# A change to a kernel

A Trainium2 kernel in raw Bass. Each change is traced through the code before it is run; then its result is given, and at the end why.

## The inputs

The reference program's inputs, by name, type and shape:

~~~text
x: float32 [1, 256, 512]
ctx_512: float32 [1, 4096, 128]
L0_xattn_Wq: float32 [2048, 512]
L0_xattn_w_kc_q: float32 [16, 128, 384]
L0_xattn_w_kc_kv: float32 [16, 128, 128]
L0_xattn_W_qr: float32 [16, 384, 64]
L0_xattn_W_kr: float32 [16, 128, 64]
L0_xattn_Wo: float32 [512, 2048]
L0_attn_Wqa: float32 [512, 128]
L0_attn_Wqb: float32 [128, 1536]
L0_attn_Wkva: float32 [512, 192]
L0_attn_Wkvb: float32 [128, 1024]
L0_attn_Wo: float32 [512, 512]
L0_ffn_router_w: float32 [32, 512]
L0_ffn_e_bias: float32 [32]
L0_ffn_W_gate: float32 [32, 512, 256]
L0_ffn_W_up: float32 [32, 512, 256]
L0_ffn_W_down: float32 [32, 256, 512]
L0_ffn_shared_gate: float32 [512, 512]
L0_ffn_shared_up: float32 [512, 512]
L0_ffn_shared_down: float32 [512, 512]
~~~

## The kernel

This version passes the check below. Parts that the changes do not touch are left out, as marked.

~~~python
from contextlib import ExitStack
import numpy as np
import concourse.bass as bass
from concourse import mybir
F32 = mybir.dt.float32
BF16 = mybir.dt.bfloat16
ACT = mybir.ActivationFunctionType
ALU = mybir.AluOpType
AX = mybir.AxisListType
P = 128
T = 256
TT = T // P
D = 512
DC = D // P
HALVES = [slice(0, D // 2), slice(D // 2, D)]
L = 4096
LT = L // P
H = 16
NPAIR = H // 2
K = 128
CQ = 384
R = 64
GROUP = 4
SLOTS = 2 * LT // GROUP
HALF = SLOTS // 2
VW = 2 * K + 1
CW = K + 1
NH2 = 16
PE2, NOPE = 64, 32
QW = PE2 + NOPE
V2 = 32
VC = V2 + 1
EARLY_HEADS = 12
E = 32
FI = 256
FC = FI // P
CAP = 10
SLOT = 32
GE = P // SLOT
NG = E // GE
W_GU = DC * 2 * FI
W_EXP = W_GU + FC * D
END_PARTS = [slice(W_GU, W_GU + D), slice(W_GU + D, W_GU + D + D // 2), slice(W_GU + D + D // 2, W_EXP)]
RING = 13
RING_LOW, RING_MID = 8, 11
TRIOS = (NG + 2) // 3
QK_BUFS, SM_BUFS, LAT_BUFS = 4, 5, 4
OUT_STEPS = H - LAT_BUFS
SH_FREES = 3
PIECED = GE
ENDING = RING + 4 * GE
XPW = E * CAP + SLOT - CAP
ROW_PARTS = [slice(0, 15), slice(15, E)]
ROUTE_GROUPS, TOP_GROUPS, TOP_EXPERTS, ROUTE_SCALE = 8, 3, 4, 2.5
NEG = -3.0e38
FILL = 3.0e38
FAR = 1000.0
EPS = 1e-5
C_ID, C_MASK, C_EARLY, C_ONES, C_IOTA, C_COS, C_SIN = 0, 128, 512, 640, 768, 784, 1040
C_END = 1296
W_PAIR = 2 * D + (CQ // P) * 2 * K + (CQ // P) * 2 * R
CHUNKS = L // 512
MAXIMA = CHUNKS * TT
def plan(first, after):
    keys = [(1, c, c if first else 2 * c - 4) for c in range(0 if first else 2, CHUNKS)]
    keys += [(2, c, SLOTS - 4 + c) for c in range(2)] if after else []
    at = [2, 3, 4, 4, 5, 6, 6, 7, 8, 8, 9, 10, 10, 11, 12, 13] if first else [None, None, *range(BIAS_SLOT)]
    maxima = [(1, m, slot) for m, slot in enumerate(at) if slot is not None]
    maxima += [(2, m, BIAS_SLOT + m) for m in range(2)] if after else []
    copies = [(d, c, slot if slot % 2 or first else slot + 1) for d, c, slot in keys]
    return [[[(d, n) for d, n, slot in what if slot == s] for what in (keys, maxima, copies)] for s in range(SLOTS)]
BIAS_SLOT = SLOTS - 2
ENTRY, STEADY, LAST_BUT_ONE, LAST = plan(True, True), plan(False, True), plan(False, False), [[[], [], []]] * SLOTS
def parts_of(todo, s):
    last = todo is LAST and s == SLOTS - 1
    return [slice(0, 512), slice(512, 1024)] if last else [slice(0, 1024)]
def order(text):
    steps = []
    for step in text.split():
        what = step.rstrip("0123456789")
        steps.append((what, int(step[len(what):])))
    return steps
PE_BEFORE = order("b0 a0 x0 x1 q0 b1 rope0 a1 b2 q1 a2 k0 rope1 b3 q2 rope2 a3 b4 k1 m0 q3 rope3 m1 k2 a4 m2 b5 k3 m3 m4 q4 a5 m5 k4 b6 m6 "
                  "m7 q5 m8 k5 m9 a6 k6 m10 b7 m11 m12 q6 k7 m13 a7 m14 m15 q7")
ACT_BEFORE = order("b0 std0 std1 a0 x0 x1 wkr0 q0 v0 b1 rope0 a1 b2 v1 q1 a2 k0 rope1 v2 b3 q2 rope2 a3 v3 k1 b4 q3 rope3 k2 a4 b5 k3 q4 a5 "
                   "k4 b6 q5 k5 a6 k6 b7 q6 k7 a7 q7")
DVE_BEFORE = order("rows0 q0 rows1 rope0 rows2 q1 k0 rope1 rows3 q2 rope2 m0 k1 q3 m1 rope3 k2 m2 m3 k3 m4 q4 m5 k4 m6 m7 m8 q5 k5 m9 m10 k6 "
                   "m11 m12 q6 m13 k7 m14 m15 q7")
PAIR_BUFS = 6
WARM_START, WARM_HEADS, WARM_TILE, WARM_LAST, WARM_CHOICE, WARM_ROWS = 9, 3, 2, 3, 3, 4
def expert(k):
    trio, r = k // GE // 3, k // GE % 3
    each = min(3, NG - 3 * trio)
    return 12 * trio + each * (k % GE) + r
def gate_up_loaded(k):
    pieces = {RING - 1: 2, **{i: DC for i in range(RING, RING + PIECED)}}
    return 16 * sum(pieces.get(i, 1) for i in range(k % RING, k + 1, RING))
def wait(eng, sem, value):
    if isinstance(value, int) and value <= 0:
        return
    eng.wait_ge(sem, value)
def wait_apart(eng, sem, value, passed):
    if not isinstance(value, int):
        eng.wait_ge(sem, value)
        eng.sem_inc(passed, 1)
    else:
        wait(eng, sem, value)
def layer(nc, a, out):
    with ExitStack() as ctx:
        def sb(name, shape, dt=F32):
            return ctx.enter_context(nc.sbuf_tensor(name, shape, dt))
        def ps(name, cols):
            return ctx.enter_context(nc.psum_tensor(name, [P, cols], F32))
        def sem(name):
            return ctx.enter_context(nc.semaphore(name))
        top = [0]
        arena = sb("arena", [P, 53200])
        def cut(cols, at=None):
            o = top[0] if at is None else at
            if at is None:
                top[0] += cols
            return arena[:, o:o + cols]
# ... lines 123 to 210 left out
        psO = [ps(f"psO{i}", 512) for i in range(2)]
        psM = ps("psM", 1024)
        psA = [psM[:, 0:512], psM[:, 512:1024]]
        psE = [psS[0][:, 0:512], psS[0][:, 512:1024]]
        psF = [psS[1][:, 0:512], psS[1][:, 512:1024]]
        sh_bank = [psF[0], psO[0], psO[1], psO[0]]
        psC = psO[0][:, 0:TT * CW].rearrange("p (s w) -> p s w", s=TT)
        def maxima_bank(q, m):
            return psS[0] if isinstance(q, int) and q == 0 and m > 2 and m % 2 else psM
        x2_banks = [[(psO[0], slice(0, D))], [(psO[1], HALVES[0]), (psF[0], HALVES[1])]]
        def values_bank(h, st):
            bank, n = (psO[st], h) if h < EARLY_HEADS else (psE[st], h - EARLY_HEADS)
            return bank[:, VC * n:VC * n + VC]
        def turned_bank(h):
            return psA[1 if h == NH2 - 1 else 0][:, 0:3 * P]
        ld_x, ld_const, ld_wkr, ld_first_wq = (sem(n) for n in ("ld_x", "ld_const", "ld_wkr", "ld_first_wq"))
        ld_ctx = [sem(f"ld_ctx{i}") for i in range(4)]
        ld_pair = [sem(f"ld_pair{i}") for i in range(PAIR_BUFS)]
        ld_out = sem("ld_out")
        dve_step = sem("dve_step")
        fill_done = sem("fill_done")
        ln_var, ln_std, ln_xn, ln_tr, ln_T = (sem(n) for n in ("ln_var", "ln_std", "ln_xn", "ln_tr", "ln_T"))
        rot_done, kr_done, vhi_done, vlo_done, krT_done, kthi_done, ktlo_done = (
            sem(n) for n in ("rot_done", "kr_done", "vhi_done", "vlo_done", "krT_done", "kthi_done", "ktlo_done"))
        ones_done, wkr_split = sem("ones_done"), sem("wkr_split")
        b_mm, b_copied, a_mm, a_copied, q_mm, qhi_done, qlo_done = (
            sem(n) for n in ("b_mm", "b_copied", "a_mm", "a_copied", "q_mm", "qhi_done", "qlo_done"))
        s_scores, s_phi, s_pf, s_hi, s_pv, s_out = (
            sem(n) for n in ("s_scores", "s_phi", "s_pf", "s_hi", "s_pv", "s_out"))
        s_plo = [sem(n) for n in ("s_plo_even", "s_plo_odd")]
        s_kmm, s_khi, s_kfree, s_mmm, s_mfree = (sem(n) for n in ("s_kmm", "s_khi", "s_kfree", "s_mmm", "s_mfree"))
        s_mx, s_negm, s_tmm, s_bias, s_rsum = (sem(n) for n in ("s_mx", "s_negm", "s_tmm", "s_bias", "s_rsum"))
        k_copied = [[sem(f"k_copied{j}{half}") for half in range(2)] for j in range(2)]
        q_copied = [sem(f"q_copied{j}") for j in range(2)]
        qmax_copied, next_copied = sem("qmax_copied"), sem("next_copied")
        ctx_done = sem("ctx_done")
        ct_mm, ct_copied, lat_mm, lat_copied, o1_mm = (
            sem(n) for n in ("ct_mm", "ct_copied", "lat_mm", "lat_copied", "o1_mm"))
        stored = sem("stored")
        ld_wa, ld_wo2, ld_qb, ld_kvb, ld_route = (
            sem(n) for n in ("ld_wa", "ld_wo2", "ld_qb", "ld_kvb", "ld_route"))
        qa_mm, qa_copied, kpe_mm, kpe_done, kpe_spread, qk_copied, v_mm, v_copied = (
            sem(n) for n in ("qa_mm", "qa_copied", "kpe_mm", "kpe_done", "kpe_spread", "qk_copied", "v_mm", "v_copied"))
        nope_mm, q2_turned, kpe_turned, v_ones = sem("nope_mm"), sem("q2_turned"), sem("kpe_turned"), sem("v_ones")
        q2_mm, q2_done, s2_mm, s2_max, s2_exp, pT_mm, pT_copied, o2_mm, o2_done, back_mm, back_copied, x2_mm = (
            sem(n) for n in ("q2_mm", "q2_done", "s2_mm", "s2_max", "s2_exp", "pT_mm", "pT_copied", "o2_mm", "o2_done",
                             "back_mm", "back_copied", "x2_mm"))
        ld_shared = [sem(f"ld_shared{i}") for i in range(2)]
        ld_gu = [sem(f"ld_gu{i}") for i in range(RING)]
        ld_down = [sem(f"ld_down{i}") for i in range(RING)]
        ld_end_down = [sem(f"ld_end_down{i}") for i in range(len(END_PARTS))]
        gu_part = sem("gu_part")
        cleared, logit_mm, sig_exp, sel_done, pos_mm, oh_done, ow_done, xp_mm, xp_copied = (
            sem(n) for n in ("cleared", "logit_mm", "sig_exp", "sel_done", "pos_mm", "oh_done", "ow_done", "xp_mm",
                             "xp_copied"))
        sh_mm, sh_silu, sh_done, gu_mm, gu_silu, hid_done, hT_mm, hT_copied, y_mm, y_copied, comb_mm, x3_done = (
            sem(n) for n in ("sh_mm", "sh_silu", "sh_done", "gu_mm", "gu_silu", "hid_done", "hT_mm", "hT_copied",
                             "y_mm", "y_copied", "comb_mm", "x3_done"))
        sp_passed, pool_passed = sem("sp_passed"), sem("pool_passed")
        block = ctx.enter_context(nc.Block())
        @block.sync
        def _(sp):
            def load_pair(n):
                if n >= PAIR_BUFS:
                    sp.wait_ge(a_mm, n - PAIR_BUFS + 1)
                sp.dma_start(w_pair[:, n % PAIR_BUFS, :], a["w_pair"][n]).then_inc(ld_pair[n % PAIR_BUFS], 16)
            def load_context(n):
                t = slice(8 * n, 8 * n + 8)
                sp.dma_start(ctx_in[:, t, :], a["ctx"][:, t, :]).then_inc(ld_ctx[n], 16)
                sp.dma_start(rope[:, t], a["rope"][:, t]).then_inc(ld_ctx[n], 16)
# ... lines 281 to 293 left out
            def copy_keys(q):
                def keys_of(j, half):
                    src, c = slice(R * j, R * j + R), slice(L // 2 * half, L // 2 * (half + 1))
                    wait_apart(sp, s_kfree, q * CHUNKS + CHUNKS // 2 * (half + 1), sp_passed)
                    wait_apart(sp, s_scores, (q - 1) * SLOTS + HALF * j + HALF // 2 * (half + 1), sp_passed)
                    sp.dma_start(k1[0:R, j, c], k_hi[src, c]).then_inc(k_copied[j][half], 16)
                    sp.dma_start(k1[R:2 * R, j, c], k_lo[src, c]).then_inc(k_copied[j][half], 16)
                    sp.dma_start(k2[0:R, j, c], k_hi[src, c]).then_inc(k_copied[j][half], 16)
                def queries_of(j):
                    wait_apart(sp, s_scores, (q - 1) * SLOTS + HALF * (j + 1), sp_passed)
                    src = slice(R * j, R * j + R)
                    for to, of in ((q1[0:R], q_hi), (q1[R:2 * R], q_hi), (q2[0:R], q_lo)):
                        sp.dma_start(to[:, j, :], of[src, bass.ds(q, 1), :].rearrange("p a s -> p (a s)")).then_inc(q_copied[j], 16)
# ... lines 307 to 331 left out
            def load_expert(k, part, done):
                sp.dma_start(ring[k % RING][:, part], a["w_exp"][expert(k)][:, part]).then_inc(done[k % RING], 16)
            gate_up, down = slice(0, W_GU), slice(W_GU, W_EXP)
            def load_whole(k):
                load_expert(k, gate_up, ld_gu)
                load_expert(k, down, ld_down)
# ... lines 338 to 348 left out
            def new(g):
                return range(RING + GE * g, min(RING + GE * (g + 1), E))
            def load_group(g, part, freed, done):
                sp.wait_ge(freed, g + 1)
                for k in new(g):
                    load_expert(k, part, done)
            quarters = [slice(2 * FI * c, 2 * FI * (c + 1)) for c in range(DC)]
            sp.wait_ge(sh_mm, 1)
            load_expert(RING - 1, slice(0, W_GU // 2), ld_gu)
            for c in range(DC - 1):
                sp.wait_ge(gu_part, c + 1)
                for k in new(0):
                    load_expert(k, quarters[c], ld_gu)
            load_group(0, quarters[DC - 1], gu_mm, ld_gu)
            load_group(1, gate_up, gu_mm, ld_gu)
            load_group(0, down, y_mm, ld_down)
            sp.wait_ge(sh_mm, SH_FREES)
            load_expert(RING - 1, slice(W_GU // 2, W_GU), ld_gu)
            load_expert(RING - 1, down, ld_down)
            load_group(1, down, y_mm, ld_down)
            last = (E - RING) // GE
            for g in range(2, last - 1):
                load_group(g, gate_up, gu_mm, ld_gu)
                load_group(g, down, y_mm, ld_down)
            load_group(last - 1, gate_up, gu_mm, ld_gu)
            load_group(last, gate_up, gu_mm, ld_gu)
            load_group(last - 1, down, y_mm, ld_down)
            sp.wait_ge(y_mm, last + 1)
            for i, part in enumerate(END_PARTS):
                for k in new(last):
                    sp.dma_start(ring[k % RING][:, part], a["w_exp"][expert(k)][:, part]).then_inc(ld_end_down[i], 16)
            for n in range(2):
                half = slice(D // 2 * n, D // 2 * (n + 1))
                sp.wait_ge(x3_done, n + 1)
                sp.dma_start(out.rearrange("a (s p) d -> p (a s) d", p=P)[:, :, half], x[:, :, half]).then_inc(stored, 16)
            sp.wait_ge(stored, 2 * 16)
        @block.gpsimd
        def _(pool):
            pool.wait_ge(wkr_split, 1)
            nc.gpsimd.tensor_tensor(wkr_lo, wkr_in, wkr_hi, ALU.subtract).then_inc(wkr_split, 1)
            pool.wait_ge(wkr_split, 2)
            def bring(q):
                wait_apart(pool, s_mmm, q * MAXIMA, pool_passed)
                nc.gpsimd.tensor_copy(q_max, q_hi[:, bass.ds(q, 1), :].rearrange("p a s -> p (a s)")).then_inc(qmax_copied, 1)
                nc.gpsimd.tensor_copy(wkr_now[:, 0, :], wkr_hi[:, bass.ds(q * P, P)]).then_inc(qmax_copied, 1)
                nc.gpsimd.tensor_copy(wkr_now[:, 1, :], wkr_lo[:, bass.ds(q * P, P)]).then_inc(qmax_copied, 1)
            def bring_next(q):
                if not (isinstance(q, int) and q == 2):
                    wait_apart(pool, s_mmm, (q - 1) * MAXIMA + 2, pool_passed)
                nc.gpsimd.tensor_copy(q_max_next, q_hi[:, bass.ds(q, 1), :].rearrange("p a s -> p (a s)")).then_inc(next_copied, 1)
                nc.gpsimd.tensor_copy(wkr_next[:, 0, :], wkr_hi[:, bass.ds(q * P, P)]).then_inc(next_copied, 1)
                nc.gpsimd.tensor_copy(wkr_next[:, 1, :], wkr_lo[:, bass.ds(q * P, P)]).then_inc(next_copied, 1)
            def low_part(p, s):
                wait_apart(pool, s_pf, p * SLOTS + s + 1, pool_passed)
                wait_apart(pool, s_pv, p * SLOTS + s - 1, pool_passed)
                nc.gpsimd.tensor_tensor(p_lo[:, s % 2, :], p_f[:, s % 2, :], p_hi[:, s % 2, :], ALU.subtract).then_inc(s_plo[0], 1)
            pool.wait_ge(qhi_done, 1)
            bring(0)
            pool.wait_ge(kr_done, 4)
            for n in range(4):
                t = slice(8 * n, 8 * n + 8)
                pool.wait_ge(vhi_done, n + 1)
                nc.gpsimd.tensor_tensor(vx[:, t, K + 1:VW], ctx_in[:, t, :], vx[:, t, 0:K], ALU.subtract).then_inc(vlo_done, 1)
# ... lines 412 to 416 left out
            def normalise(h):
                o = ctx_all[:, :, bass.ds(h, 1), :].rearrange("p s a d -> p (s a) d")
                wait_apart(pool, s_rsum, h + 1, pool_passed)
                nc.gpsimd.tensor_tensor(o, raw[:, :, 0:K], rsum.unsqueeze(2).to_broadcast([P, TT, K]), ALU.mult).then_inc(ctx_done, 1)
            pool.wait_ge(qhi_done, NPAIR)
            bring(1)
            def body(p, after=True):
                for s in range(0, SLOTS, 2):
                    if not (isinstance(p, int) and p == NPAIR - 1):
                        low_part(p, s)
                    if s == 0 and not (isinstance(p, int) and p == 0):
                        normalise(p * 2 - 1)
                    if s == HALF:
                        normalise(p * 2)
                    if after and s == 4:
                        bring_next(p + 2)
                    if after and s == BIAS_SLOT - 2:
                        bring(p + 2)
# ... lines 435 to 455 left out
        def _(act):
            def root(n, s):
                m = mv.rearrange("p (s c) -> p s c", c=4)
                act.wait_ge(ln_var, TT * (n - 1) + s + 1)
                nc.scalar.activation(m[:, s, 2:3], m[:, s, 1:2], ACT.Sqrt).then_inc(ln_std, 1)
            def turned_x(n, s):
                act.wait_ge(ln_tr, TT * (n - 1) + s + 1)
                nc.scalar.copy(xnT[:, :, P * s:P * s + P], psE[s].rearrange("p (c s) -> p c s", c=DC)).then_inc(ln_T, 1)
            def std(n):
                for s in range(TT):
                    root(n, s)
                    turned_x(n, s)
            def values_high(n):
                act.wait_ge(kr_done, n + 1)
                nc.scalar.copy(vx[:, 8 * n:8 * n + 8, 0:K], ctx_in[:, 8 * n:8 * n + 8, :]).then_inc(vhi_done, 1)
            def rope_high(n):
                act.wait_ge(krT_done, n + 1)
                nc.scalar.copy(kt_hi[:, 1024 * n:1024 * n + 1024], psS[0][:, :]).then_inc(kthi_done, 1)
            def query(what, n):
                if what == "b":
                    act.wait_ge(b_mm, n + 1)
                    wait(act, a_mm, n - 1)
                    nc.scalar.copy(b_sb[:, n % 2, :], psF[0][:, 0:2 * R]).then_inc(b_copied, 1)
                elif what == "a":
                    act.wait_ge(a_mm, n + 1)
                    wait(act, q_mm, n - 1)
                    nc.scalar.copy(a_sb[:, n % 2, :], psO[0][:, :]).then_inc(a_copied, 1)
                else:
                    act.wait_ge(q_mm, n + 1)
                    nc.scalar.copy(q_hi[:, n, :], psF[1][:, 0:T]).then_inc(qhi_done, 1)
            def keys_high(q, c):
                act.wait_ge(s_kmm, q * CHUNKS + c + 1)
                if c % (CHUNKS // 2) == 0:
                    wait(act, k_copied[0][c // (CHUNKS // 2)], q * 48)
                    wait(act, k_copied[1][c // (CHUNKS // 2)], q * 48)
                nc.scalar.copy(k_hi[:, 512 * c:512 * c + 512], psO[1][:, :]).then_inc(s_khi, 1)
            def body(p, todo):
                for s in range(SLOTS):
                    t = p * SLOTS + s
                    act.wait_ge(s_scores, t + 1)
                    wait(act, s_hi, t - 1)
                    wait(act, s_plo[s % 2], p * HALF + s // 2)
                    nc.scalar.activation(p_hi[:, s % 2, :], psS[s % 2][:, :], ACT.Exp).then_inc(s_phi, 1)
                    for part in parts_of(todo, s):
                        nc.scalar.activation(p_f[:, s % 2, part], psS[s % 2][:, part], ACT.Exp).then_inc(s_pf, 1)
                    for d, c in todo[s][2]:
                        keys_high(p + d, c)
            for what, n in ACT_BEFORE:
# ... lines 504 to 507 left out
                elif what == "wkr":
                    act.wait_ge(ld_wkr, 16)
                    nc.scalar.copy(wkr_hi, wkr_in).then_inc(wkr_split, 1)
                elif what == "v":
                    values_high(n)
# ... lines 513 to 523 left out
            for h in range(H):
                act.wait_ge(ct_mm, h + 1)
                wait(act, lat_mm, h - 1)
                nc.scalar.copy(ctxT[:, h % 2, :], psS[0][:, 512 * (h % 2):512 * (h % 2) + T]).then_inc(ct_copied, 1)
            std(2)
            act.wait_ge(qa_mm, 1)
            nc.scalar.copy(qa, psA[0][:, 0:T]).then_inc(qa_copied, 1)
            act.wait_ge(qa_mm, 2)
            nc.scalar.copy(ckv, psA[1][:, 0:T]).then_inc(qa_copied, 1)
            def nope_part(h):
                act.wait_ge(nope_mm, h // 4 + 1)
                wait(act, s2_mm, h - QK_BUFS + 1)
                nc.scalar.copy(qk[PE2:QW, h % QK_BUFS, :], psA[1][NOPE * (h % 4):NOPE * (h % 4 + 1), :]).then_inc(qk_copied, 1)
            def exps(h):
                m = sm[:, h % SM_BUFS, :]
                act.wait_ge(s2_max, h + 1)
                nc.scalar.activation(m[:, 0:P], m[:, 0:P], ACT.Exp, bias=negm2[:, h, 0:1], scale=-1.0).then_inc(s2_exp, 1)
                nc.scalar.activation(m[:, P:3 * P], m[:, P:3 * P], ACT.Exp, bias=negm2[:, h, 1:2], scale=-1.0).then_inc(s2_exp, 1)
            def weights_back(h):
                act.wait_ge(pT_mm, h + 1)
                wait(act, o2_mm, h - 1)
                nc.scalar.copy(pT[:, h % 2, :], turned_bank(h)).then_inc(pT_copied, 1)
            def values_copied(st):
                act.wait_ge(v_mm, st + 1)
                nc.scalar.copy(v2[:, st, :, 0:V2], psO[st][:, :].rearrange("p (h v) -> p h v", h=NH2)).then_inc(v_copied, 1)
            for i in range(NH2 + 3):
                if i < NH2:
                    nope_part(i)
                if i == 0:
                    act.wait_ge(kpe_done, 1)
                    nc.scalar.copy(qk[0:PE2, 1:QK_BUFS, T:2 * T], qk[0:PE2, 0:1, T:2 * T].to_broadcast([PE2, QK_BUFS - 1, T])).then_inc(kpe_spread, 1)
                if 1 <= i <= TT:
                    values_copied(i - 1)
# ... lines 557 to 560 left out
            for st in range(TT):
                act.wait_ge(back_mm, st + 1)
                nc.scalar.copy(xnT[:, 0:DC - 1, P * st:P * st + P], psF[st][:, 0:(DC - 1) * P].rearrange("p (c s) -> p c s", c=DC - 1)).then_inc(back_copied, 1)
            act.wait_ge(back_mm, TT + 1)
            nc.scalar.copy(xnT[:, DC - 1, :], psE[0][:, 2 * P:4 * P]).then_inc(back_copied, 1)
            std(3)
            def group_silu(g):
                act.wait_ge(gu_mm, g + 1)
                wait(act, hT_mm, g - 1)
                nc.scalar.activation(hid[:, g % 2, :], psF[g % 2][:, 0:FI], ACT.Silu).then_inc(gu_silu, 1)
            def group_back(g):
                act.wait_ge(hT_mm, g + 1)
                if g == 0:
                    act.wait_ge(cleared, 5)
                wait(act, y_mm, g - 2)
                o = CAP * (g % 3)
                nc.scalar.copy(hT[g % 3].rearrange("p c (j n) -> p (c j) n", j=GE)[:, :, o:o + CAP],
                               psE[g % 2][:, 0:FI].rearrange("p (j n) -> p j n", n=SLOT)[:, :, 0:CAP]).then_inc(hT_copied, 1)
            def shared_silu(i):
                act.wait_ge(sh_mm, i + 1)
                nc.scalar.activation(hs[:, i, :], sh_bank[i][:, 0:T], ACT.Silu).then_inc(sh_silu, 1)
            act.wait_ge(logit_mm, 1)
            nc.scalar.activation(small[0], psA[0][:, 0:TT * E], ACT.Exp, scale=-1.0).then_inc(sig_exp, 1)
            shared_silu(0)
            def rows_copied(part):
                cols = slice(CAP * ROW_PARTS[part].start, CAP * ROW_PARTS[part].stop)
                for c in range(DC):
                    act.wait_ge(xp_mm, DC * part + c + 1)
                    nc.scalar.copy(xpT[:, c, cols], psE[c % 2][:, cols]).then_inc(xp_copied, 1)
            rows_copied(0)
            for g in range(NG):
                group_silu(g)
                if g == 2:
                    shared_silu(3)
                    act.wait_ge(back_mm, TT + 2)
                    nc.scalar.copy(owT.rearrange("p g t -> p (g t)"), psS[0][:, 0:TRIOS * T]).then_inc(back_copied, 1)
                group_back(g)
                if g == 1:
                    rows_copied(1)
                    shared_silu(1)
                    shared_silu(2)
        @block.vector
        def _(dve):
            def low_query(n):
                dve.wait_ge(qhi_done, n + 1)
                nc.vector.tensor_tensor(q_lo[:, n, :], psF[1][:, 0:T], q_hi[:, n, :], ALU.subtract).then_inc(qlo_done, 1)
            steps = [0]
            def link(ins):
                steps[0] += 1
                ins.then_inc(dve_step, 1)
                dve.wait_ge(dve_step, steps[0])
            def variance(n, s, chunks):
                m = mv[:, 4 * s:4 * s + 4]
                link(nc.vector.bn_aggr(m[:, 0:2], bn[:, s, 0:chunks, :]))
                nc.vector.tensor_scalar_add(m[:, 1:2], m[:, 1:2], EPS).then_inc(ln_var, 1)
            def normalised(n, s):
                m = mv[:, 4 * s:4 * s + 4]
                dve.wait_ge(ln_std, TT * (n - 1) + s + 1)
                link(nc.vector.reciprocal(m[:, 3:4], m[:, 2:3]))
                for half in HALVES:
                    nc.vector.tensor_scalar(xn[:, s, half], x[:, s, half], m[:, 0:1], m[:, 3:4],
                                            ALU.subtract, ALU.mult).then_inc(ln_xn, 1)
            def residual(s, bank, cols, chunk):
                link(nc.vector.tensor_tensor(x[:, s, cols], bank[:, cols], x[:, s, cols], ALU.add))
                link(nc.vector.bn_stats(bn[:, s, chunk, :], x[:, s, cols]))
            nc.vector.memset(kt_hi[:, 0:512], 1.0).then_inc(fill_done, 1)
# ... lines 627 to 635 left out
            def rope_rows(n):
                t = slice(8 * n, 8 * n + 8)
                dve.wait_ge(ld_ctx[n], 32)
                for half in range(2):
                    o, i = slice(64 * half, 64 * half + 64), slice(64 - 64 * half, 128 - 64 * half)
                    nc.vector.tensor_tensor(turned[:, :, o].rearrange("p t (i e) -> p t i e", e=2), ctx_in[:, t, i].rearrange("p t (i e) -> p t i e", e=2),
                                            rope[:, t, 1, 32 * half:32 * half + 32].unsqueeze(3).to_broadcast([P, 8, 32, 2]), ALU.mult).then_inc(rot_done, 1)
                dve.wait_ge(rot_done, 2 * n + 2)
                link(nc.vector.tensor_tensor(ctx_in[:, t, :].rearrange("p t (i e) -> p t i e", e=2), ctx_in[:, t, :].rearrange("p t (i e) -> p t i e", e=2),
                                             rope[:, t, 0, :].unsqueeze(3).to_broadcast([P, 8, 64, 2]), ALU.mult))
                nc.vector.tensor_tensor(ctx_in[:, t, :], ctx_in[:, t, :], turned, ALU.add).then_inc(kr_done, 1)
                dve.wait_ge(kr_done, n + 1)
            def rope_low(n):
                dve.wait_ge(kthi_done, n + 1)
                nc.vector.tensor_tensor(kt_lo[:, 1024 * n:1024 * n + 1024], psS[0][:, :],
                                        kt_hi[:, 1024 * n:1024 * n + 1024], ALU.subtract).then_inc(ktlo_done, 1)
            def keys_low(q, c):
                dve.wait_ge(s_khi, q * CHUNKS + c + 1)
                nc.vector.tensor_tensor(k_lo[:, 512 * c:512 * c + 512], psO[1][:, :], k_hi[:, 512 * c:512 * c + 512], ALU.subtract).then_inc(s_kfree, 1)
            def maximum(q, m):
                c, st = m // TT, m % TT
                dve.wait_ge(s_mmm, q * MAXIMA + m + 1)
                nc.vector.reduce_max(maxes[:, :, st, c], maxima_bank(q, m)[:, :].rearrange("p (j n) -> p j n", j=2), AX.X).then_inc(s_mfree, 1)
                if m == MAXIMA - 1:
                    dve.wait_ge(s_mfree, q * MAXIMA + MAXIMA)
                    nc.vector.reduce_max(mx4, maxes.rearrange("p j s c -> p (j s) c"), AX.X).then_inc(s_mx, 1)
                    dve.wait_ge(s_mx, q + 1)
                    nc.vector.tensor_scalar_mul(negm, mx4, -1.0).then_inc(s_negm, 1)
            def bias_rows(q):
                wait(dve, s_scores, q * SLOTS)
                dve.wait_ge(s_tmm, q + 1)
                nc.vector.tensor_copy(q2[R:R + 1, :, :], psO[1][R:R + 1, :].rearrange("p (j s) -> p j s", j=2)).then_inc(s_bias, 1)
            def head_out(p, j):
                hd = p * 2 + j
                dve.wait_ge(s_pv, hd * HALF + HALF)
                wait(dve, ctx_done, hd)
                nc.vector.tensor_copy(raw, psC).then_inc(s_out, 1)
                dve.wait_ge(s_out, hd + 1)
                nc.vector.reciprocal(rsum, raw[:, :, K]).then_inc(s_rsum, 1)
# ... lines 675 to 714 left out
            for h in range(H):
                dve.wait_ge(lat_mm, h + 1)
                wait(dve, o1_mm, h - LAT_BUFS + 1)
                nc.vector.tensor_copy(latT[:, h % LAT_BUFS, :], psA[h % 2][:, 0:T]).then_inc(lat_copied, 1)
            def after_tiles(n, done, first, banks):
                for s in range(TT):
                    for i, (bank, cols) in enumerate(banks[s]):
                        dve.wait_ge(done, first + s + i)
                        residual(s, bank, cols, i)
                    variance(n, s, len(banks[s]))
                    normalised(n, s)
# ... lines 726 to 729 left out
            def turn(out_ap, bank, b, done):
                nc.vector.tensor_tensor(out_ap, bank[0:PE2, 0:T], cos2[0:PE2, :], ALU.mult).then_inc(done, 1)
                nc.vector.tensor_tensor(rope_b[0:PE2, b, :], bank[PE2:P, 0:T], sin2[PE2:P, :], ALU.mult).then_inc(done, 1)
# ... lines 733 to 762 left out
            def te(i):
                return small[i].rearrange("p (t e) -> p t e", t=TT)
            def step(ins):
                steps[0] += 1
                return ins.then_inc(dve_step, 1)
            def first(out_ap, v, width, count, top, left):
                spare = 8 - count
                for t in range(TT):
                    step(nc.vector.max(top[:, t, spare:spare + 8], v[:, t, 0:width]))
                dve.wait_ge(dve_step, steps[0])
                for t in range(TT):
                    step(nc.vector.match_replace(left[:, t, 0:width + spare], top[:, t, 0:8], v[:, t, 0:width + spare], NEG))
                dve.wait_ge(dve_step, steps[0])
                return nc.vector.tensor_scalar(out_ap, left[:, :, 0:width], NEG, None, ALU.is_equal)
# ... lines 777 to 806 left out
            def shared_product(i):
                dve.wait_ge(sh_silu, i + 1)
                nc.vector.tensor_tensor(hs[:, i, :], sh_bank[i][:, T:2 * T], hs[:, i, :], ALU.mult).then_inc(sh_done, 1)
            shared_product(0)
            dve.wait_ge(cleared, 2)
            dve.wait_ge(pos_mm, 1)
            for part in ROW_PARTS:
                n = part.stop - part.start
                for t in range(TT):
                    nc.vector.tensor_tensor(oh[:, t, CAP * part.start:CAP * part.stop].rearrange("p (e s) -> p e s", e=n), psA[1][:, E * t + part.start:E * t + part.stop].unsqueeze(2).to_broadcast([P, n, CAP]),
                                            const[:, C_IOTA:C_IOTA + CAP].unsqueeze(1).to_broadcast([P, n, CAP]), ALU.is_equal).then_inc(oh_done, 1)
            link(nc.vector.reciprocal(small[6][:, 2:4], wsum))
            for t in range(TT):
                link(nc.vector.tensor_scalar(te(5)[:, t, :], te(5)[:, t, :], small[6][:, 2 + t:3 + t], ROUTE_SCALE, ALU.mult, ALU.mult))
            for t in range(TT):
                dve.wait_ge(oh_done, TT + t + 1)
                for rows, width, e0 in ((2 * GE, 3 * CAP, 0), (GE, 2 * CAP, 24)):
                    n = rows * width // CAP
                    nc.vector.tensor_tensor(ow[:, t, SLOT * rows * (e0 // 12):SLOT * rows * (e0 // 12) + SLOT * rows].rearrange("p (j n) -> p j n", n=SLOT)[:, :, 0:width].rearrange("p j (r s) -> p j r s", s=CAP),
                                            oh[:, t, CAP * e0:CAP * (e0 + n)].rearrange("p (j r s) -> p j r s", j=rows, s=CAP),
                                            te(5)[:, t, e0:e0 + n].rearrange("p (j r) -> p j r", j=rows).unsqueeze(3).to_broadcast([P, rows, width // CAP, CAP]), ALU.mult).then_inc(ow_done, 1)
            def summed(trio):
                dve.wait_ge(y_mm, 3 * trio + 3)
                nc.vector.tensor_copy(y[:, trio % 2, :], psA[trio % 2][:, :]).then_inc(y_copied, 1)
            def summed_last(n):
                half = slice(D // 2 * n, D // 2 * (n + 1))
                dve.wait_ge(y_mm, NG + n)
                nc.vector.tensor_copy(y[:, (TRIOS - 1) % 2, half], psA[n][:, half]).then_inc(y_copied, 1)
            for g in range(NG):
                dve.wait_ge(gu_silu, g + 1)
                nc.vector.tensor_tensor(hid[:, g % 2, :], psF[g % 2][:, FI:2 * FI], hid[:, g % 2, :], ALU.mult).then_inc(hid_done, 1)
                if g == 1:
                    shared_product(1)
                    shared_product(2)
                elif g == 2:
                    shared_product(3)
                if g % 3 == 2:
                    summed(g // 3)
            dve.wait_ge(comb_mm, 1)
            for n in range(2):
                summed_last(n)
            for n in range(2):
                dve.wait_ge(comb_mm, TRIOS + n)
                nc.vector.tensor_copy(x[:, :, D // 2 * n:D // 2 * (n + 1)], psO[n][:, :].rearrange("p (s d) -> p s d", s=TT)).then_inc(x3_done, 1)
        @block.tensor
        def _(pe):
            mm = nc.tensor.matmul
            def warm(n, bank, of=const[:, C_EARLY:C_EARLY + 256].bitcast(BF16)):
                for _ in range(n):
                    mm(bank[:, 0:512], of[:, 0:P], of[:, 0:512], start=True, stop=True)
            pe.wait_ge(fill_done, 1)
            warm(WARM_START, psF[1], kt_hi)
            def xn_transposed(n, s):
                for c in range(DC):
                    if c % 2 == 0:
                        pe.wait_ge(ln_xn, 2 * (TT * (n - 1) + s) + c // 2 + 1)
                    last = nc.tensor.transpose(psE[s][:, P * c:P * c + P], xn[:, s, P * c:P * c + P], ident)
                last.then_inc(ln_tr, 1)
            def rope_transposes(n):
                pe.wait_ge(kr_done, n + 1)
                wait(pe, ktlo_done, n)
                if n == 0:
                    pe.wait_ge(ln_T, TT)
                for i in range(8):
                    last = nc.tensor.transpose(psS[0][:, P * i:P * i + P], ctx_in[:, 8 * n + i, :], ident)
                last.then_inc(krT_done, 1)
            def query(what, n):
                w = w_pair[:, n % PAIR_BUFS, :]
# ... lines 875 to 902 left out
            def keys(q, c):
# ... lines 904 to 920 left out
                mm(psO[1][:, :], w[:, 0, :], kt_lo[:, n], start=False, stop=False)
                mm(psO[1][:, :], w[:, 1, :], kt_hi[:, n], start=False, stop=True).then_inc(s_kmm, 1)
            def maximum(q, m):
                c, st = m // TT, m % TT
# ... lines 925 to 935 left out
            def bias(q, after):
                pe.wait_ge(s_negm, q + 1)
                pe.wait_ge(s_kfree, q * CHUNKS + CHUNKS + (2 if after else 0))
                for j in range(2):
                    for st in range(TT):
                        last = mm(psO[1][R:R + 1, T * j + P * st:T * j + P * st + P], negm[:, TT * j + st:TT * j + st + 1], ident_b, start=True, stop=True)
                last.then_inc(s_tmm, 1)
# ... lines 943 to 960 left out
            def context_hi(p, s):
                g, t = s % HALF, p * SLOTS + s
                pe.wait_ge(s_phi, t + 1)
                if g == 0:
                    wait(pe, s_out, p * 2 + s // HALF)
                for i in range(GROUP):
                    for st in range(TT):
                        ph = p_hi[:, s % 2, T * i + P * st:T * i + P * st + P]
                        mm(psC[:, st, :], ph, vx[:, GROUP * g + i, 0:CW], start=g == 0 and i == 0 and st == 0, stop=False, skip_group_check=True)
                        last = mm(psC[:, st, 0:K], ph, vx[:, GROUP * g + i, CW:VW], start=False, stop=False, skip_group_check=True)
                last.then_inc(s_hi, 1)
            def context_lo(p, s):
                g = s % HALF
                pe.wait_ge(s_plo[s % 2], p * HALF + s // 2 + 1)
                for i in range(GROUP):
                    if i == GROUP // 2 and isinstance(p, int) and (p, s) == (NPAIR - 1, SLOTS - 1):
                        pe.wait_ge(s_plo[1], NPAIR * HALF + 1)
                    for st in range(TT):
                        last = mm(psC[:, st, :], p_lo[:, s % 2, T * i + P * st:T * i + P * st + P], vx[:, GROUP * g + i, 0:CW],
                                  start=False, stop=g == HALF - 1 and i == GROUP - 1, skip_group_check=True)
                last.then_inc(s_pv, 1)
# ... lines 982 to 1029 left out
            def context_turned(h):
                pe.wait_ge(ctx_done, h + 1)
                for st in range(TT):
                    last = nc.tensor.transpose(psS[0][:, 512 * (h % 2) + P * st:512 * (h % 2) + P * st + P], ctx_all[:, st, h, :], ident)
                last.then_inc(ct_mm, 1)
# ... lines 1035 to 1039 left out
            def projected(g, st):
                pe.wait_ge(lat_copied, g + 1)
                if g == 0:
                    pe.wait_ge(s_out, H)
                return mm(psO[st][:, :], latT[:, g % LAT_BUFS, P * st:P * st + P], wo1[:, g, :], start=g == 0, stop=g == H - 1)
            for h in range(H + 2):
# ... lines 1046 to 1048 left out
                if 1 <= h <= H:
                    g = h - 1
                    pe.wait_ge(ct_copied, g + 1)
                    wait(pe, lat_copied, g - 1)
                    mm(psA[g % 2][:, 0:T], wkv[:, g, :], ctxT[:, g % 2, :], start=True, stop=True).then_inc(lat_mm, 1)
                if h >= 2:
                    last = projected(h - 2, 0)
# ... lines 1056 to 1079 left out
            def values(st):
                if st == 0:
                    pe.wait_ge(kpe_turned, 2)
                mm(psO[st][:, :], ckv[:, P * st:P * st + P], w_vb, start=True, stop=True).then_inc(v_mm, 1)
            def queries(h):
                if h == 0:
                    pe.wait_ge(ld_qb, 16)
                if h % 4 == 0:
                    wait(pe, qk_copied, h)
                    w = slice(NOPE * h, NOPE * (h + 4))
                    mm(psA[1][:, 0:T], w_qn[:, w], qa, start=True, stop=True)
                    mm(psA[1][:, T:2 * T], w_kn[:, w], ckv, start=True, stop=True).then_inc(nope_mm, 1)
                wait(pe, q2_turned, 2 * h - 2)
                mm(psE[h % 2][:, 0:T], w_qb[:, h, :], qa, start=True, stop=True).then_inc(q2_mm, 1)
            def scores2(h):
                if h == 0:
                    pe.wait_ge(kpe_done, 1)
                elif h == 1:
                    pe.wait_ge(kpe_spread, 1)
                pe.wait_ge(q2_done, h + 1)
                pe.wait_ge(qk_copied, h + 1)
                wait(pe, s2_max, h - 1)
                q, k = qk[0:QW, h % QK_BUFS, 0:T], qk[0:QW, h % QK_BUFS, T:2 * T]
                mm(psF[h % 2][:, 0:P], q[:, 0:P], k[:, 0:P], start=True, stop=True)
                mm(psF[h % 2][:, P:3 * P], q[:, P:T], k, start=True, stop=True).then_inc(s2_mm, 1)
            def transposes2(h):
                pe.wait_ge(s2_exp, 2 * h + 2)
                wait(pe, pT_copied, h if h < NH2 - 1 else 0)
                if h == NH2 - 1:
                    pe.wait_ge(qk_copied, NH2)
                for i in range(3):
                    last = nc.tensor.transpose(turned_bank(h)[:, P * i:P * i + P], sm[:, h % SM_BUFS, P * i:P * i + P], ident)
                last.then_inc(pT_mm, 1)
            def values2(h):
                pe.wait_ge(pT_copied, h + 1)
                if h == 0:
                    pe.wait_ge(v_copied, TT)
                    pe.wait_ge(v_ones, 1)
                elif h == EARLY_HEADS:
                    pe.wait_ge(q2_turned, 2 * NH2)
                mm(values_bank(h, 0), pT[:, h % 2, 0:P], v2[:, 0, h, :], start=True, stop=True)
                mm(values_bank(h, 1), pT[:, h % 2, P:2 * P], v2[:, 0, h, :], start=True, stop=False)
                mm(values_bank(h, 1), pT[:, h % 2, 2 * P:3 * P], v2[:, 1, h, :], start=False, stop=True).then_inc(o2_mm, 1)
            def attended_turned(st):
                pe.wait_ge(o2_done, st + 1)
                for c in range(DC - 1):
                    last = nc.tensor.transpose(psF[st][:, P * c:P * c + P], xn[:, st, P * c:P * c + P], ident)
                last.then_inc(back_mm, 1)
            def attended_turned_last():
                pe.wait_ge(o2_done, 2 * TT)
                for st in range(TT):
                    last = nc.tensor.transpose(psE[0][:, P * (st + 2):P * (st + 3)], xn[:, st, P * (DC - 1):D], ident)
                last.then_inc(back_mm, 1)
            def out2(st, i, chunks):
                bank, cols = x2_banks[st][i]
                for c in chunks:
                    last = mm(bank[:, cols], xnT[:, c, P * st:P * st + P], wo2[:, c, cols], start=c == 0, stop=c == DC - 1)
                return last
# ... lines 1138 to 1173 left out
            def shared_hidden(i):
                if i == 0:
                    pe.wait_ge(ld_shared[0], 16)
                elif i == DC - 1:
                    pe.wait_ge(sh_done, 2)
                for n in range(2):
                    for c in range(DC):
                        last = mm(sh_bank[i][:, T * n:T * n + T], sh_in[:, i, n, c, :], xnT[:, c, :], start=c == 0, stop=c == DC - 1)
                last.then_inc(sh_mm, 1)
            def shared_out(i):
                if i == 0:
                    pe.wait_ge(ld_shared[1], 16)
                    pe.wait_ge(sh_done, DC)
                for st in range(TT):
                    for n in range(2):
                        mm(psO[n][:, D // 2 * st:D // 2 * (st + 1)], hs[:, i, P * st:P * st + P], sd[:, i, halves[n]],
                           start=i == 0 and st == 0, stop=False, skip_group_check=True)
# ... lines 1191 to 1197 left out
            mm(psA[1][:, E:2 * E], ones, chosen[:, 0, :], start=True, stop=False)
            mm(psA[1][:, E:2 * E], early, chosen[:, 1, :], start=False, stop=True).then_inc(pos_mm, 1)
            warm(WARM_ROWS, psF[1])
            pe.wait_ge(cleared, 2)
            def chosen_rows(part, c):
                wait(pe, xp_copied, DC * part + c - 1)
                cols = slice(CAP * ROW_PARTS[part].start, CAP * ROW_PARTS[part].stop)
                for st in range(TT):
                    if c == 0:
                        pe.wait_ge(oh_done, TT * part + st + 1)
                    last = mm(psE[c % 2][:, cols], xn[:, st, P * c:P * c + P], oh[:, st, cols], start=st == 0, stop=st == TT - 1)
                last.then_inc(xp_mm, 1)
            def weights_by_slot():
                pe.wait_ge(ow_done, 2 * TT)
                pe.wait_ge(xp_copied, 2 * DC)
                for trio in range(TRIOS):
                    for st in range(TT):
                        o = T * trio + P * st
                        last = nc.tensor.transpose(psS[0][:, o:o + P], ow[:, st, P * trio:P * trio + P], ident)
                last.then_inc(back_mm, 1)
# ... lines 1218 to 1238 left out
            def hidden_back(g):
                pe.wait_ge(hid_done, g + 1)
                wait(pe, hT_copied, g - 1)
                if g == 2:
                    pe.wait_ge(back_copied, TT + 2)
                for c in range(FC):
                    last = nc.tensor.transpose(psE[g % 2][:, P * c:P * c + P], hid[:, g % 2, P * c:P * c + P], ident)
                last.then_inc(hT_mm, 1)
            def down(g):
                trio = g // 3
                pe.wait_ge(hT_copied, g + 1)
                wait(pe, y_copied, min(trio, TRIOS - 1))
                for j in range(GE):
                    k = GE * g + j
                    if k < ENDING:
                        pe.wait_ge(ld_down[k % RING], 16 * (k // RING + 1))
                def product(c, bank, out):
                    for j in range(GE):
                        k = GE * g + j
                        o = W_GU + D * c
                        last = mm(bank[SLOT * j:SLOT * j + SLOT, out], hT[g % 3][:, c, SLOT * j:SLOT * j + SLOT], ring[k % RING][:, o + out.start:o + out.stop],
                                  start=g % 3 == 0 and c == 0, stop=(g % 3 == 2 or g == NG - 1) and c == FC - 1, skip_group_check=True)
                    return last
                for c in range(FC):
# ... lines 1263 to 1266 left out
                    else:
                        for n in range(2):
# ... lines 1269 to 1271 left out
                            if g == NG - 1 and c == FC - 1:
                                last.then_inc(y_mm, 1)
                if g < NG - 1:
                    last.then_inc(y_mm, 1)
            def combine(trio):
                pe.wait_ge(y_copied, trio + 1)
                for st in range(TT):
                    for n in range(2):
                        last = mm(psO[n][:, D // 2 * st:D // 2 * (st + 1)], owT[:, trio, P * st:P * st + P], y[:, trio % 2, halves[n]],
                                  start=False, stop=False, skip_group_check=True)
                last.then_inc(comb_mm, 1)
            def joined_rows():
                for st in range(TT):
                    for n in range(2):
                        mm(psO[n][:, D // 2 * st:D // 2 * (st + 1)], ident, x[:, st, halves[n]], start=False, stop=False, skip_group_check=True)
            def combine_last(n):
                pe.wait_ge(y_copied, TRIOS + n)
                for st in range(TT):
                    last = mm(psO[n][:, D // 2 * st:D // 2 * (st + 1)], owT[:, TRIOS - 1, P * st:P * st + P], y[:, (TRIOS - 1) % 2, halves[n]],
                              start=False, stop=True, skip_group_check=True)
                last.then_inc(comb_mm, 1)
            chosen_rows(0, 0)
            for c in range(1, DC):
# ... lines 1295 to 1352 left out
def rows(w, parts=P):
    return np.asarray(w).reshape(-1, parts, w.shape[1]).transpose(1, 0, 2)
# ... lines 1355 to 1388 left out
def kernel(**inputs):
    import concourse.bacc as bacc
    from concourse.bass_utils import run_bass_kernel_spmd
    nc = bacc.Bacc("TRN2", target_bir_lowering=False, num_devices=1)
    arrays = lay_out(inputs)
    aps = {n: nc.dram_tensor(n, v.shape, F32, kind="ExternalInput").ap() for n, v in arrays.items()}
    out = nc.dram_tensor("out", (1, T, D), F32, kind="ExternalOutput").ap()
    layer(nc, aps, out)
    r = run_bass_kernel_spmd(nc, [arrays], core_ids=[0])
    return r.results[0]["out"]
~~~

## The check

Each version is built for the chip and then run in the instruction-level simulator with its race detector on. The run must end, and the outputs must be finite and agree with the reference within bounds. A version can fail by a data race, a semaphore race, a deadlock, NaN or inf, wrong values, a read of memory that it has not written, or a refusal by the build. The simulator fills memory that was never written with NaN and refuses most reads of bytes that still belong to an earlier tile. The race detector takes semaphore waits and drains, with what follows from them, as order. Queue order serves between TensorE's matmuls and transposes, except in the row-tile case below; on another engine it does not order a compute instruction's write after an earlier compute instruction's read, whatever the distance. It also counts as data races, when nothing orders them, two engines on one PSUM bank and 32-partition quadrant, reads included; two matmuls from different row tiles of one tiling mode into one bank and quadrant; and two Pool instructions in which different Q7 cores both read or both write the same 16 partitions, the cores being counted from each operand's start partition. A wait on an engine's compute instruction covers its earlier compute instructions. Most reads of SBUF or PSUM bytes last written under another tensor's name are refused, padding included.

## Change 1, to the kernel above

~~~diff
--- before.py
+++ after.py
@@ -599,6 +599,11 @@
                     rows_copied(1)
                     shared_silu(1)
                     shared_silu(2)
+            act.wait_ge(y_mm, NG + 1)
+            act.wait_ge(y_copied, TRIOS)
+            nc.scalar.copy(y[:, (TRIOS - 1) % 2, HALVES[1]], psA[1][:, HALVES[1]]).then_inc(y_copied, 1)
+            act.wait_ge(comb_mm, TRIOS + 1)
+            nc.scalar.copy(x[:, :, HALVES[1]], psO[1][:, :].rearrange("p (s d) -> p s d", s=TT)).then_inc(x3_done, 1)
         @block.vector
         def _(dve):
             def low_query(n):
@@ -828,10 +833,9 @@
             def summed(trio):
                 dve.wait_ge(y_mm, 3 * trio + 3)
                 nc.vector.tensor_copy(y[:, trio % 2, :], psA[trio % 2][:, :]).then_inc(y_copied, 1)
-            def summed_last(n):
-                half = slice(D // 2 * n, D // 2 * (n + 1))
-                dve.wait_ge(y_mm, NG + n)
-                nc.vector.tensor_copy(y[:, (TRIOS - 1) % 2, half], psA[n][:, half]).then_inc(y_copied, 1)
+            def summed_last():
+                dve.wait_ge(y_mm, NG)
+                nc.vector.tensor_copy(y[:, (TRIOS - 1) % 2, HALVES[0]], psA[0][:, HALVES[0]]).then_inc(y_copied, 1)
             for g in range(NG):
                 dve.wait_ge(gu_silu, g + 1)
                 nc.vector.tensor_tensor(hid[:, g % 2, :], psF[g % 2][:, FI:2 * FI], hid[:, g % 2, :], ALU.mult).then_inc(hid_done, 1)
@@ -843,11 +847,9 @@
                 if g % 3 == 2:
                     summed(g // 3)
             dve.wait_ge(comb_mm, 1)
-            for n in range(2):
-                summed_last(n)
-            for n in range(2):
-                dve.wait_ge(comb_mm, TRIOS + n)
-                nc.vector.tensor_copy(x[:, :, D // 2 * n:D // 2 * (n + 1)], psO[n][:, :].rearrange("p (s d) -> p s d", s=TT)).then_inc(x3_done, 1)
+            summed_last()
+            dve.wait_ge(comb_mm, TRIOS)
+            nc.vector.tensor_copy(x[:, :, HALVES[0]], psO[0][:, :].rearrange("p (s d) -> p s d", s=TT)).then_inc(x3_done, 1)
         @block.tensor
         def _(pe):
             mm = nc.tensor.matmul
~~~

### Trace

1. Hunks in order.
   - Hunk 1 (ACT, after the group loop): wait `y_mm` at `NG + 1`, wait `y_copied` at `TRIOS`, copy `psA[1]` half 1 into `y` half 1 and increment `y_copied`. Then wait `comb_mm` at `TRIOS + 1`, copy `psO[1]` into `x` half 1 and increment `x3_done`.
   - Hunk 2 (DVE): `summed_last` loses its argument and copies only `psA[0]` half 0 into `y`.
   - Hunk 3 (DVE): one `summed_last()`, one wait `comb_mm` at `TRIOS`, one copy of `psO[0]` into `x` half 0 incrementing `x3_done`. The DVE waits removed are `y_mm` at `NG + 1` and `comb_mm` at `TRIOS + 1`; both reappear on ACT.

2. Constants. E = 32, P/SLOT gives GE = 4, so NG = 8 and TRIOS = (8+2)//3 = 3. The last `y` slot is (3-1) % 2 = 0. The halves are columns 0:256 and 256:512.

3. `y_mm`. `if g < NG - 1: last.then_inc(y_mm, 1)` gives 7 increments for g = 0..6. For g = 7, `if g == NG - 1 and c == FC - 1` sits inside `for n in range(2)` and gives values 8 and 9. All come from PE. DVE waits 8 for half 0 and ACT waits 9 for half 1. Lines 1263-1266 and 1269-1271 are partly left out, so the bank of each product is not fully shown; the removed code read `psA[n][:, half]` after `NG + n`, and the new reads use the same bank and value pairs.

4. `y_copied`. DVE's `summed(0)` at g = 2 gives 1 and `summed(1)` at g = 5 gives 2; g = 7 does not satisfy g % 3 == 2. `summed_last()` gives 3, then ACT gives 4. Could ACT's increment stand in for DVE's third? ACT first executes `act.wait_ge(y_copied, TRIOS)`, and only DVE's three increments reach 3. The PE waits `TRIOS + n`, 3 and 4, each have one possible set of increments. `down` waits at most `min(trio, TRIOS - 1)` = 2, also DVE only. The order on this semaphore is fully forced.

5. Overwriting `y` slot 0. `combine(0)` on PE reads `y[:, 0, halves[n]]` and increments `comb_mm` to 1. ACT writes half 1 of that slot without its own wait on `comb_mm`. Is that a write after an unordered read? DVE runs `dve.wait_ge(comb_mm, 1)` before `summed_last()`, and ACT waits for that instruction's increment, so the read precedes ACT's write by transitivity. DVE's own earlier write in `summed(0)` is covered by the same wait. The two halves written are disjoint columns.

6. PSUM banks for the `y` copies. DVE reads `psA[0]`, ACT reads `psA[1]`; `psM` has 1024 fp32 columns, so these are two 2 KiB banks. DVE's last read of `psA[1]` was `summed(1)`, before value 3 of `y_copied`. PE's last product into `psA[1]` is covered by `y_mm` 9. The Trainium skill's PSUM page says accesses to different banks run clean, and that ScalarE may read PSUM. No conflict is found among the printed lines.

7. `comb_mm`. `combine(0)`, `combine(1)`, `combine_last(0)`, `combine_last(1)` give 1, 2, 3, 4; the calls themselves lie in left-out lines, but the waits `TRIOS + n` on `y_copied` fit this order. DVE waits 3 before reading `psO[0]`, ACT waits 4 before reading `psO[1]`. Each `psO` is one 512-column bank, so simultaneous ACT and DVE reads do not share one. While DVE reads `psO[0]`, `combine_last(1)` writes `psO[1]`, again another bank.

8. Deadlock. ACT's wait for `comb_mm` 4 needs `combine_last(1)`, which needs `y_copied` 4, which is ACT's previous instruction. That instruction needs `y_copied` 3 from DVE, which needs `y_mm` 8 and `comb_mm` 1 only. There is no cycle here.

9. Writes to `x`. `joined_rows` on PE reads `x`; a PE increment reached later covers it if it is issued before `combine_last`, as `combine_last`'s `stop=True` fits. DVE's earlier reads of `x` in `normalised` and writes in `residual` precede DVE's third `y_copied` increment, which ACT has waited on. Half 1 written by ACT and half 0 written by DVE are disjoint. Shapes: `x[:, :, HALVES[1]]` is [128, 2, 256] and the rearranged bank is [128, 2, 256]. Both operands are fp32 and legal for ScalarE.

10. `x3_done`. SP runs, for n = 0: `sp.wait_ge(x3_done, n + 1)`, value 1, then stores `x[:, :, half]` with half = 0:256. For n = 1 it waits for 2 and stores 256:512. Before the change DVE made both increments in order, so value 1 meant half 0. Now DVE adds one for half 0 and ACT adds one for half 1. Is ACT's increment ordered after DVE's? The waits that the change puts on ACT before its `x` copy are `y_mm` 9, from PE, `y_copied` 3, inherited from DVE's instruction before the `x` copy, and `comb_mm` 4, from PE. In `combine_last` PE waits for DVE only through `y_copied`; nothing in PE's `combine_last(1)` waits for DVE's copy of `psO[0]`.

11. A schedule that shows it. PE reaches `comb_mm` 3 and soon after 4. DVE's copy for half 0 is delayed; ACT sees 4, copies half 1, and raises `x3_done` from 0 to 1. SP's wait for 1 passes and the store reads half 0 of `x`, which DVE is still writing. In the likely timing DVE raises it first, with correct data, yet the wait for 1 can be met by either of two unordered increments. The second wait at 2 needs both and is sound.

12. Is there a line that could close this? The printed SP code waits only on `x3_done` before each store; `wait_ge(stored, 2 * 16)` comes afterwards. No other wait on DVE's copy exists on SP. The DMA's read of half 0 against DVE's write is the consequence of the ambiguous wait, and the data race is its dependent.

13. Weighing. The `y_copied` handoff is carefully serialised and closes. The `x3_done` handoff is not: different engines increment it and SP's wait at 1 can be met by either. This holds in the code's ordering whatever timing the simulator takes. Values would probably be right in the simulated timing, so the race detector is what should stop it. The forecast is a semaphore race on `x3_done`, with a data race on `x` half 0 as the less likely first report.

Verdict before the run: it fails with a semaphore race (chance of passing: 4 in 100).

### Result

The version failed with a semaphore race.

~~~text
SemaphoreRace: Activation (I-1443) increments semaphore 252:x3_done from 1 to 2 and is not ordered after SP (I-307)'s wait for it >= 1, which can be met by DVE (I-2359) (incremented it to 1) and also by this update: on hardware the wait may pass after either.
~~~

## Trying a fix

Steps 10 and 11 found this: SP (I-307) waits for `x3_done` >= 1, DVE (I-2359) raises it to 1, and Activation (I-1443) raises it to 2 unordered. Half 1 needs its own count; `y_copied` at `TRIOS + 2` supplies one and leaves the copies parallel.

~~~diff
--- before.py
+++ after.py
@@ -380,5 +380,8 @@
             for n in range(2):
                 half = slice(D // 2 * n, D // 2 * (n + 1))
-                sp.wait_ge(x3_done, n + 1)
+                if n == 0:
+                    sp.wait_ge(x3_done, 1)
+                else:
+                    sp.wait_ge(y_copied, TRIOS + 2)
                 sp.dma_start(out.rearrange("a (s p) d -> p (a s) d", p=P)[:, :, half], x[:, :, half]).then_inc(stored, 16)
             sp.wait_ge(stored, 2 * 16)
@@ -604,5 +607,5 @@
             nc.scalar.copy(y[:, (TRIOS - 1) % 2, HALVES[1]], psA[1][:, HALVES[1]]).then_inc(y_copied, 1)
             act.wait_ge(comb_mm, TRIOS + 1)
-            nc.scalar.copy(x[:, :, HALVES[1]], psO[1][:, :].rearrange("p (s d) -> p s d", s=TT)).then_inc(x3_done, 1)
+            nc.scalar.copy(x[:, :, HALVES[1]], psO[1][:, :].rearrange("p (s d) -> p s d", s=TT)).then_inc(y_copied, 1)
         @block.vector
         def _(dve):
~~~

Only DVE now raises `x3_done`, once, for half 0. ACT's `x` copy raises `y_copied` from 4 to 5 after `comb_mm` 4, hence after PE's wait for 4, so no earlier wait can count it. SP's wait for 5 needs all five increments. The remaining risk is a second fault on `x` or `y` in the left-out call order; the printed waits appear to cover both. Chance of passing: 91 in 100.

The patched version passed the check.

The run confirms that the patched version passes the check; it was not run on a chip. The patch cures the fault: each store now waits on a count that only its own half can complete, and neither `x` copy waits for the other. It adds no needless order, because ACT's last copy already follows the other four increments of `y_copied`. It gives up only that semaphore's plain meaning, since its fifth count stands for a copy into `x`. The printed lines show no other place to mend.

## Why change 1 failed

The rule, from the message: an increment that a wait did not count, but that could also meet it, must be ordered after the wait or after the increments that the wait counted; here ACT's increment is ordered after neither. Before the change both increments came from DVE's in-order queue, so 1 always meant half 0. A chip would be exposed too: engines synchronise only through semaphores, so with ACT first, the store could send half 0 before DVE has written it. That order is not run.

The trace in hindsight. The forecast before the run was right, by the reported cause. Step 10 decided it, and step 11 gives the order that misleads SP; both hold. The recounts for the failing version hold as well: NG = 8, TRIOS = 3, `y_mm` to 9, `y_copied` to 4, `comb_mm` to 4. Steps 3, 7 and 9 leaned on left-out lines for the product banks, the calls of `combine` and the place of `joined_rows`. The patched version passed with those accesses unchanged, which settles them for the check. The data race on `x` half 0 in step 12 would be a consequence of the same wait; the run did not report it, and the patched version does not have it.

To carry over. When one of two increments of a counted semaphore moves to another engine, check every wait for an intermediate value: the increment that the wait does not count, if it could also meet the wait, must be ordered after the wait, or after the increments that the wait counts, as `act.wait_ge(y_copied, TRIOS)` orders ACT's increment of `y_copied` after DVE's three.
